# A change to a kernel

A Trainium2 kernel in raw Bass. Each change is traced through the code before it is run; then its result is given, and at the end why.

## The inputs

The reference program's inputs, by name, type and shape:

~~~text
x: float32 [12500, 64]
src: int32 [200000]
dst: int32 [200000]
edge_attr_64: float32 [200000, 64]
edge_weight1: float32 [200000, 1]
L0_gnn_We1: float32 [64, 64]
L0_gnn_be1: float32 [64]
L0_gnn_We2: float32 [64, 64]
L0_gnn_be2: float32 [64]
L0_gnn_Wn1: float32 [128, 128]
L0_gnn_bn1: float32 [128]
L0_gnn_Wn2: float32 [128, 64]
L0_gnn_bn2: float32 [64]
L0_gnn_Ws1: float32 [64, 64]
L0_gnn_bs1: float32 [64]
L0_gnn_Ws2: float32 [64, 64]
L0_gnn_bs2: float32 [64]
~~~

## The kernel

This version passes the check below. Parts that the changes do not touch are left out, as marked.

~~~python
from contextlib import ExitStack
import numpy as np
import concourse.bass as bass
from concourse import mybir
from concourse.alu_op_type import AluOpType as ALU
F32 = mybir.dt.float32
BF16 = mybir.dt.bfloat16
I32 = mybir.dt.int32
U8 = mybir.dt.uint8
ACT = mybir.ActivationFunctionType
AX_X = mybir.AxisListType.X
LN2 = float(np.log(2.0))
P = 128
PAIR = 2 * P
QUAD = 2 * PAIR
HALF = 64
W = 46
RING = 4
ARING = 16
EPS = 1e-5
SHARES = 2
# ... lines 22 to 27 left out
ROWS_TURN = (12, 8, 12, 12, 8, 12, 12, 8, 12, 12, 8, 12)
HAND = 8
ROWS_FIRST = tuple(sum(ROWS_TURN[:n]) for n in range(len(ROWS_TURN)))
# ... lines 31 to 34 left out
def steps(eng, first, last, peel, unroll, body, tail=0):
# ... lines 36 to 50 left out
def gnn_layer(nc, x, src, dst, edge_attr, dist, We1, be1, We2, be2, Wn1, bn1, Wn2, bn2,
              Ws1, bs1, Ws2, bs2, out):
    N, D = x.shape
    E = src.shape[0]
    F = 2 * D
    assert D == 64 and F == P and N > P
    PB = 125
    GN = 4 * PB
# ... lines 59 to 65 stand in the diff
    SB += SB % 2
    NQ = -(-E // QUAD)
    FULL = E // QUAD
    REM = E - FULL * QUAD
    REMP = REM - PAIR
    assert FULL == NQ - 1 and REMP > 0 and PAIR % REMP == 0 and REMP % 64 == 0
    NT = 4 * NQ
    RG = -(-NQ // P)
    RL = NQ - (RG - 1) * P
    assert RG > 1 and RL > 1
    ROW_QUADS = [ROWS0 + ROWS_EVERY * i for i in range(ROWS_N)]
# ... lines 77 to 91 stand in the diff
        return P if g < RG - 1 else RL
    with ExitStack() as ctx:
        ctx.enter_context(nc.allow_non_contiguous_dma(reason="small tables"))
        def sb(name, shape, dt=F32):
            return ctx.enter_context(nc.sbuf_tensor(name, shape, dt))
# ... lines 97 to 99 left out
        b_tab = nc.dram_tensor("b_tab", (N, F), F32, kind="Internal").ap()
# ... lines 101 to 115 left out
        ws1 = sb("ws1", [P, D])
# ... lines 117 to 120 left out
        ws2d = sb("ws2d", [P, 2, D])
# ... lines 122 to 124 left out
        bs1c = sb("bs1c", [P, 1])
# ... lines 126 to 131 left out
        rows_d = sb("rows_d", [P, RG, QUAD])
        rel_u8 = sb("rel_u8", [P, RG, QUAD], U8)
        dmin = sb("dmin", [P, RG, 2])
# ... lines 135 to 140 stand in the diff
        w_all = sb("w_all", [1, NQ * 2], I32)
        wb_all = sb("wb_all", [1, NQ * 2], I32)
        srcT = sb("srcT", [P, NT], I32)
# ... lines 144 to 148 left out
        acc = sb("acc", [P, SB * P])
        xs = sb("xs", [P, NB, D])
# ... lines 151 to 153 left out
        share = sb("share", [P, SHARES, 4, F])
# ... lines 155 to 169 left out
        dst_i = rows_d[:, :, :].rearrange("p g e -> p (g e)")[:, 0:NT].bitcast(I32)
        row_at = rows_i[0:1, :, :, :].rearrange("p a g e -> p (a g e)")[:, 0:ROWS_N * P]
        gen_flat = sb("gen_flat", [P, 10 * P])
# ... lines 173 to 181 stand in the diff
        ps_xe, ps_s = ps[:, 4, :], ps[:, 7, :]
        ps_hg = [ps[:, 6, :], ps[:, 5, :]]
        ps_t = [ps[:, 4, 0:2 * PB], ps[:, 5, 0:2 * PB]]
        ps_sh = [ps[0:PB, 0:2, 0:2 * F], ps[0:PB, 2:4, 0:2 * F]]
        ps_iota = ps_s[:, 3 * P:3 * P + W]
        ps_lt = ps[:, 0:2, 3 * P:3 * P + PB]
# ... lines 188 to 195 stand in the diff
        ld_soon = sem("ld_soon")
        ld_dst, ld_dist, ld_wn, ld_w, ld_bd, ld_b = (sem(n) for n in (
            "ld_dst", "ld_dist", "ld_wn", "ld_w", "ld_bd", "ld_b"))
# ... lines 199 to 206 left out
        sh_st = [sem(f"sh_st{k}") for k in range(SHARES)]
        xg_b, lt_mm, lt_e, ls_mm, ls_b = (sem(n) for n in ("xg_b", "lt_mm", "lt_e", "ls_mm", "ls_b"))
        s_ea = {k: sem(f"s_ea{k}") for k in range(0, RING, 2)}
        s_ga = [sem(f"s_ga{k}") for k in range(ARING)]
        s_bw = {k: sem(f"s_bw{k}") for k in range(0, BRING, 2)}
        s_rel = {k: sem(f"s_rel{k}") for k in range(0, RING, 2)}
        xe_t, xe_e, oht_b, oh_b, z_mm, z_abs, z_exp, z_ln, hid_b, hg_mm, gc_b, msg_b, sc_mm, flushed = (
# ... lines 214 to 222 left out
        x_sum, x_two, xc_ready = sem("x_sum"), sem("x_two"), sem("xc_ready")
        h_mm, h_abs, h_relu, h_exp, h_ln, h_b, y_mm, y_add, y_sq, y_sum, y_out, s_out = (sem(n) for n in (
            "h_mm", "h_abs", "h_relu", "h_exp", "h_ln", "h_b", "y_mm", "y_add", "y_sq", "y_sum", "y_out", "s_out"))
        v_eps, v_ln, r_exp, r_sq, r_cor, r_ready = (sem(n) for n in ("v_eps", "v_ln", "r_exp", "r_sq", "r_cor", "r_ready"))
        block = ctx.enter_context(nc.Block())
        def row(v):
            return v.rearrange("(a f) -> a f", a=1)
        def col(v):
            return v.rearrange("(f a) -> f a", a=1)
# ... lines 232 to 237 stand in the diff
        def _(sp):
            def load_tail(t, to, done):
                sp.dma_start(to[0:RL - 1, RG - 1, :],
# ... lines 241 to 274 left out
            def load_bw(q, v, firsts):
                if reached(q, BRING):
                    sp.wait_ge(z_mm, q - (BRING - 2))
                for n, first in enumerate(firsts):
                    sp.dma_start(bw[n % 2 * HALF:n % 2 * HALF + W, v + n // 2, :].bitcast(U8),
                                 b_bytes[bass.ds(first, W * F * 4)].rearrange("(r b) -> r b", b=F * 4)).then_inc(s_bw[v], 16)
            def load_rows(q):
# ... lines 282 to 289 left out
                first, n = ROWS_FIRST[turn], ROWS_TURN[turn]
# ... lines 291 to 296 left out
            def hand_rows(q):
                i, off = divmod(q - (ROWS0 - 4), ROWS_EVERY)
                if 0 <= i < ROWS_N and off == 0:
                    quad = ROW_QUADS[i]
                    sp.wait_ge(s_stage[i % 2], P * 16 * (i // 2 + 1))
                    sp.wait_ge(xe_t, quad - (ARING - 1))
                    sp.dma_start(ga[:, quad % ARING, 1, 1, :], stage[:, i % 2, :]).then_inc(handed, 16)
# ... lines 304 to 309 stand in the diff
            load_x(0)
            for q in range(0, RING, 2):
                load_ea(q, q)
# ... lines 313 to 317 left out
            def store_share(g, slot):
                if isinstance(g, int) and g < SHARES:
                    sp.wait_ge(sh_act, g + 1)
# ... lines 321 to 326 stand in the diff
                sp.wait_ge(sh_st[slot], half * 16 + 16)
            for g in range(SHARES):
                store_share(g, g)
# ... lines 330 to 334 left out
            def fast_step(q, v):
                if v % 2:
                    return
                u = v % RING
                n = 1 if isinstance(q, int) and q == NQ - 1 else 2
                if v % 4 == 0:
                    m = min(4, NQ - q)
                    _, starts[0:2 * m] = nc.values_load_multi_w_load_instructions(
                        wb_all[0:1, bass.ds(q * 2, 2 * m)], engines=(mybir.EngineType.SP,), min_val=0, max_val=(N - W) * F * 4,
                        skip_runtime_bounds_check_because=IN_RANGE)
                firsts = starts[v % 4 * 2:v % 4 * 2 + 2 * n]
                load_rel(q, u)
                load_bw(q, v, firsts)
                if reached(q, RING):
                    load_ea(q, u)
                load_rows(q)
                hand_rows(q)
# ... lines 352 to 360 left out
            def store(g):
                sp.wait_ge(y_out, g + 1)
                rows = out[bass.ds(g * GN, GN), :].rearrange("(p b) d -> p (b d)", b=4)
                sp.dma_start(rows, xs[0:PB, bass.ds(g * 4, 4), :].rearrange("p b d -> p (b d)")).then_inc(s_out, 16)
# ... lines 365 to 373 left out
            with sp.Else():
                sp.sem_inc(handed, (ROWS0 - ARING) // HAND * 16)
# ... lines 376 to 382 left out
                for q in range(BRING, NQ):
                    if q in X_STEP:
                        load_x(X_STEP[q])
                    stored, made, node = (q - 12) // 4, (q - 7) // 4, (q - (ahead + STEPS - 1)) // STEPS
                    if q % 4 == 0 and 1 <= stored < NG:
                        share_stored(stored // 2, stored % 2)
                    fast_step(q, q % BRING)
                    if q % 4 == 3 and SHARES <= made < NG:
# ... lines 391 to 399 stand in the diff
            pool.wait_ge(consts, 1)
            pool.affine_select(out=ident[:, :], in_=ident[:, :], compare_op=ALU.not_equal, fill=1.0,
# ... lines 402 to 410 left out
            def fast_step(q):
                if q == 0:
                    pool.wait_ge(ld_soon, 16)
                if q == SOON:
                    pool.wait_ge(row_e, 1)
                if q >= P and q % P == 0:
                    pool.wait_ge(row_e, 2 * RG + q // P + 1)
                if q >= ARING:
                    pool.wait_ge(xe_t, q - (ARING - 1))
                to, idx, done = ga[:, q % ARING], srcT[:, 4 * q:4 * q + 4], s_ga[q % ARING]
                if q in ROW_QUADS:
                    gather(to, idx, 0, done)
                    gather(to, idx, 1, done)
                    gather(to, idx, 2, done, 32)
                else:
                    gather_rows(to, idx, done)
# ... lines 427 to 445 left out
        def _(pe):
            pe.wait_ge(consts, 2)
            def transpose_rows(k, g, n):
                rows = rows_of(g)
                if n >= 2:
                    pe.wait_ge(row_e, n - 1)
                for t in range(4):
                    first = (t // 2) * PAIR + t % 2
                    mm = pe.transpose(ps[:, 6 + n % 2, t * P:t * P + rows],
                                      rows_f[k][0:rows, g, first:first + PAIR - 1:2], ident[0:rows, 0:rows])
                mm.then_inc(row_t, 1)
            def turn(g):
                pe.wait_ge(ld_x[0], 16)
                for h in range(2):
                    mm = pe.transpose(ps_t[g % 2][:, h * PB:(h + 1) * PB],
                                      xs[0:PB, 4 * g + 2 * h:4 * g + 2 * h + 2, :].rearrange("p c d -> p (c d)"),
                                      ident[0:PB, 0:PB])
                mm.then_inc(t_mm, 1)
            def shares(g):
                pe.wait_ge(t_e, g + 1)
                for h in range(2):
                    for c in range(2):
                        half = slice(c * D, (c + 1) * D)
                        mm = pe.matmul(ps_sh[g % 2][:, c, h * F:(h + 1) * F], xT[half, g % 2, h, :], wn1[half, 1, :],
                                       start=True, stop=True)
                mm.then_inc(sh_mm, 1)
# ... lines 472 to 474 left out
            pe.transpose(ps[0:1, 5, 0:P], spanmax[:, 0:1], ident[:, :]).then_inc(span_t, 1)
# ... lines 476 to 500 left out
            for hg in ps_hg:
                mm = pe.matmul(hg, ident[:, :], bsum[:, :, :, :].rearrange("p h k d -> p (h k d)"), start=True, stop=True)
# ... lines 503 to 505 left out
            def transposes(q, v):
# ... lines 507 to 509 left out
                if v % HAND == 0 and reached(q, ARING):
                    pe.wait_ge(handed, q * (16 // HAND) - (16 // HAND * ARING - 16))
# ... lines 512 to 515 left out
                for j in range(2):
                    mm = pe.transpose(ps_xe[:, PAIR + j * P:PAIR + (j + 1) * P],
                                      ga[:, v, j, :, :].rearrange("p k d -> p (k d)"), ident[:, :])
                mm.then_inc(xe_t, 1)
            def gates_in(u, slot):
                for j in range(2):
                    half = slice(j * D, (j + 1) * D)
                    for k in range(2):
                        mm = pe.matmul(ps[k * D:(k + 1) * D, 2 * (u % 2) + j, PAIR:PAIR + P], we1[half, :],
                                       xe[half, slot, 0, k * P:(k + 1) * P], start=True, stop=True)
                return mm
            def share_turn(s):
                pe.wait_ge(xg_b, s)
                for h in range(2):
                    mm = pe.transpose(ps_lt[:, h, :], xg[0:PB, 2 * h:2 * h + 2, :].rearrange("p c d -> p (c d)"),
                                      ident[0:PB, 0:PB])
                mm.then_inc(lt_mm, 4)
            def share_half(s, h):
                pe.wait_ge(lt_e, s - (2 * h + 1))
                for c in range(2):
                    half = slice(c * D, (c + 1) * D)
                    mm = pe.matmul(ps_lsh[:, c, :], xT[half, 0, h, :], wn1[half, 1, :], start=True, stop=True,
                                   skip_group_check=True)
                mm.then_inc(ls_mm, 2)
# ... lines 540 to 544 left out
            def front(q, v, node=None, share_off=None):
                u, b = v % RING, v % BRING
                pe.wait_ge(xe_e, q + 1)
                if reached(q, 2):
                    pe.wait_ge(hid_b, q - 1)
                pe.wait_ge(oht_b, q + 1)
                pe.wait_ge(s_bw[b - b % 2], per_ring(q, b, BRING, 64) - (32 if isinstance(q, int) and q == NQ - 1 else 0))
                for end in range(2):
                    for k in range(2):
                        half = slice(k * D, (k + 1) * D)
                        near = slice(k * HALF, k * HALF + W)
                        weights, rows = (wn1[half, 0, :], xe[half, u, 1, :]) if end == 0 else (bw[near, b, :], ohT[near, u % 2, :])
                        pe.matmul(ps[:, 2 * (u % 2) + k, 0:PAIR], weights, rows,
                                  start=(end == 0), stop=(end == 1), skip_group_check=True)
                if node is not None:
                    node_step(q, *node)
                if share_off is not None:
                    share_step(q, share_off)
                gates_in(u, u).then_inc(z_mm, 1)
            def mid(q, u, hg):
                pe.wait_ge(hid_b, q + 1)
                pe.wait_ge(filled, q + 1)
                for t in range(4):
                    pe.matmul(hg[:, t * D:(t + 1) * D], hid[:, u % 2, t * P:(t + 1) * P], wn2[:, :],
                              start=False, stop=False, skip_group_check=True)
                gates = hg[:, PAIR:2 * PAIR].rearrange("p (k j d) -> p k j d", k=2, j=2)
                for j in range(2):
                    mm = pe.matmul(gates[:, :, j, :], hid[:, u % 2, QUAD + j * P:QUAD + (j + 1) * P],
                                   we2[:, :].rearrange("p (k d) -> p k d", k=2),
                                   start=False, stop=(j == 1), skip_group_check=True)
                mm.then_inc(hg_mm, 1)
            def back(q, u, sums=ps_s):
                pe.wait_ge(oh_b, q + 1 if isinstance(q, int) and q == NQ - 1 else q + 2)
                pe.wait_ge(msg_b, q + 1)
                if reached(q, 1) and sums is ps_s:
                    pe.wait_ge(flushed, q)
                for j in range(2):
                    for k in range(2):
                        mm = pe.matmul(sums[k * D:(k + 1) * D, 0:W], msg[:, u % 2, 2 * k + j, :],
                                       oh[:, u, 2 * k + j, :], start=(j == 0), stop=(j == 1))
                mm.then_inc(sc_mm, 1)
            def node_hidden(g, hidden_units=ps_h):
                sums = acc[:, bass.ds(g * GN, GN)].rearrange("f (p b) -> f b p", b=4)
                for h in range(2):
                    for c in range(2):
                        mm = pe.matmul(hidden_units[:, c, :], ws1d[:, h, :, :].rearrange("f i d -> f (i d)"), sums[:, 2 * h + c, :],
                                       start=(h == 0), stop=(h == 1), skip_group_check=True)
                mm.then_inc(h_mm, 1)
            def node_out(g, y=ps_y):
                pe.wait_ge(h_b, g + 1)
                if reached(g, 1):
                    pe.wait_ge(y_add, g)
                for c in range(2):
# ... lines 598 to 603 stand in the diff
                    node_hidden(g)
                if off == 3:
                    node_out(g)
            def fast_step(s, v, node=None, share_off=None):
                known = isinstance(s, int)
                u = v % RING
                if known and s == 0:
                    transposes(0, 0)
                    transposes(1, 1)
                if not known or s < NQ:
                    front(s, v, node, share_off)
                if not known or s + 2 < NQ:
                    transposes(s + 2, (v + 2) % ARING)
                if not known or s >= 3:
                    back(s - 3, (u - 3) % RING)
                if not known or 1 <= s <= NQ:
                    mid(s - 1, (u - 1) % RING, ps_hg[(u - 1) % 2])
            def general_step(q, u):
                pe.wait_ge(s_ea[u - u % 2], per_ring(q, u, RING, 16) + (16 if isinstance(q, int) and q == NQ - 1 else 0))
# ... lines 623 to 627 left out
                for end in range(2):
                    for j in range(2):
                        mm = pe.transpose(ps[:, 4 + end, PAIR + j * P:PAIR + (j + 1) * P],
                                          ga[:, end, j, :, :].rearrange("p k d -> p (k d)"), ident[:, :])
                mm.then_inc(xe_t, 1)
# ... lines 633 to 642 left out
                with pe.Fori(0, SB // 2) as b:
                    for k in range(2):
# ... lines 645 to 647 left out
                        for t in range(4):
                            mm = pe.matmul(ps_s[0:D, 0:P], msg[:, u % 2, t, :], gen_oh[:, k, t, :],
                                           start=(t == 0), stop=(t == 3))
                        mm.then_inc(g_mm[k], 1)
            general = general_of(pe)
# ... lines 653 to 661 stand in the diff
                for s in range(SHARE0, ARING):
                    fast_step(s, s, None, s % 4)
                with pe.Fori(ARING, SHARE1 - ARING + 1, ARING) as s:
                    for u in range(ARING):
                        fast_step(s + u, u, None, u % 4)
                steps(pe, SHARE1, NODE0, 0, ARING, fast_step)
# ... lines 668 to 690 stand in the diff
            def evacuate_rows(to, g, n):
                act.wait_ge(row_t, n + 1)
                rows = rows_of(g)
                tv = to[:, 4 * P * g:4 * (P * g + rows)].rearrange("p (r t) -> p t r", t=4)
                pv = ps[:, 6 + n % 2, :].rearrange("p (t r) -> p t r", t=4)[:, :, 0:rows]
# ... lines 696 to 709 left out
            for h in range(2):
                half = slice(h * D, (h + 1) * D)
                act.dma_start(be1c[half, :], col(be1)).then_inc(ld_w, 16)
                act.dma_start(bs1c[half, :], col(bs1)).then_inc(ld_w, 16)
                act.dma_start(ws1[half, :], Ws1).then_inc(ld_w, 16)
# ... lines 715 to 722 left out
            for h in range(2):
                ins = act.activation(iota_p[h * HALF:(h + 1) * HALF, :], iota_pi[h * HALF:(h + 1) * HALF, :], ACT.Copy,
                                     bias=float(-HALF * h))
# ... lines 726 to 748 left out
            for r in range(RG):
                tv, pv = evacuate_rows(cutT, r, RG + 1 + r)
                act.activation(tv, pv, ACT.Sigmoid, bias=cutb[:, 0:1], scale=-5.0).then_inc(row_e, 1)
# ... lines 752 to 762 left out
            def sizes(q, u):
# ... lines 764 to 769 left out
                act.activation(lg[:, u % 2, QUAD:QUAD + PAIR].rearrange("p (j e) -> p j e", j=2), z[:, :, PAIR:PAIR + P],
                               ACT.Abs, bias=be1c[:, 0:1]).then_inc(z_abs, 1)
            def exps(q, u):
                act.wait_ge(z_abs, q + 1)
                act.activation(lg[:, u % 2, :], lg[:, u % 2, :], ACT.Exp, scale=-1.0).then_inc(z_exp, 1)
            def logs(q, u):
                act.wait_ge(z_exp, q + 1)
                act.activation(lg[:, u % 2, :], lg[:, u % 2, :], ACT.Ln, bias=1.0).then_inc(z_ln, 1)
            def fill(q, hg, ring):
                if reached(q, ring):
                    act.wait_ge(msg_b, q - (ring - 1))
                act.copy(hg, bsum[:, :, :, :].rearrange("p h k d -> p (h k d)")).then_inc(filled, 1)
            def share_rows(s):
                act.copy(xg[0:PB, :, :], xs[0:PB, bass.ds(s + 2 - SHARE0 + 4 * SHARES, 4), :]).then_inc(xg_b, 4)
# ... lines 784 to 786 left out
            def fast_step(q, u, node=None, share_off=None):
                if isinstance(q, int) and q == 0:
                    evacuate(0, 0)
                    evacuate(1, 1)
                sizes(q, u)
                if share_off == 0:
                    share_turned(q)
                if node is not None and node[1] == 0:
                    node_sizes(node[0])
                if not isinstance(q, int) or q + 2 < NQ:
                    evacuate(q + 2, (u + 2) % RING)
                exps(q, u)
                fill(q, ps_hg[u % 2], 2)
                logs(q, u)
                if share_off == 2:
                    share_rows(q)
                if node is not None:
                    node_step(*node)
            def general_step(q, u):
                act.wait_ge(xe_t, q + 1)
                act.copy(xe[:, 0, :, :].rearrange("p h e -> p (h e)"), ps_xe[:, :])
                act.copy(xe[:, 1, 1, :], ps[:, 5, PAIR:2 * PAIR]).then_inc(xe_e, 1)
# ... lines 809 to 812 left out
            def node_sizes(g, z=ps_h):
                act.wait_ge(h_mm, g + 1)
                act.activation(lgn[:, :].rearrange("p (c n) -> p c n", c=2), z, ACT.Abs, bias=bs1c[:, 0:1]).then_inc(h_abs, 1)
                act.activation(reln[:, :].rearrange("p (c n) -> p c n", c=2), z, ACT.Relu, bias=bs1c[:, 0:1]).then_inc(h_relu, 1)
            def node_log(g):
                act.wait_ge(h_abs, g + 1)
                act.activation(lgn[:, :], lgn[:, :], ACT.Exp, scale=-1.0).then_inc(h_exp, 1)
                act.wait_ge(h_exp, g + 1)
                act.activation(lgn[:, :], lgn[:, :], ACT.Ln, bias=1.0).then_inc(h_ln, 1)
            def node_square(g):
# ... lines 823 to 832 stand in the diff
                if off == 5:
                    node_square(g)
                if off == 6:
                    node_root(g)
# ... lines 837 to 847 stand in the diff
                        act.wait_ge(ld_x[1], 16)
                    fast_step(s, s % RING, None, s % 4 if s >= 2 else None)
                for n in range(2, NS):
                    act.wait_ge(ld_x[n], 16)
                    with act.Fori(4 * X_GROUPS[n] - 8, 4 * X_GROUPS[n + 1] - 11, 4) as s:
                        for u in range(4):
                            fast_step(s + u, u, None, u)
                for s in range(SHARE1 - 4, SHARE1):
                    fast_step(s, s % RING, None, 0 if s % 4 == 0 else None)
                steps(act, SHARE1, NODE0, 0, RING, fast_step)
# ... lines 858 to 883 stand in the diff
            def link(ins):
                chain[0] += 1
                ins.then_inc(dve_chain, 1)
                dve.wait_ge(dve_chain, chain[0])
            dve.memset(rows_i[:, 1, RG - 1, :], N - 1).then_inc(rows_filled, 1)
            dve.memset(cutb[:, :], 17.5)
            dve.memset(epsb[:, :], EPS)
# ... lines 891 to 898 left out
            link(dve.tensor_copy(quad_f[:, :], iota_pi[:, :]))
            for g in range(RG):
                past = P * g - (NODE0 - BACK)
# ... lines 902 to 908 stand in the diff
            link(ins)
            link(dve.tensor_scalar(lim_b[:, :], lim_b[:, :], float(GN * SHARES - W - (W - 1)), None, ALU.max))
            dve.wait_ge(ld_dst, 16 * N_DST)
            link(dve.tensor_copy(rows_f[1][:, :, :], rows_i[:, 1, :, :]))
            drows = rows_f[1][:, :, :].rearrange("p g (k e) -> p g k e", k=2)
            dve.tensor_reduce(dmax[:, :, 0, :], drows, AX_X, ALU.max)
            link(dve.tensor_reduce(dmin[:, :, :], drows, AX_X, ALU.min))
            link(dve.tensor_scalar(dmin[:, :, :], dmin[:, :, :], float(N - W), None, ALU.min))
            dve.tensor_copy(w_i[:, :, :], dmin[:, :, :]).then_inc(w_ready, 1)
            dve.tensor_scalar(wb_i[:, :, :], dmin[:, :, :], float(F * 4), None, ALU.mult).then_inc(wb_ready, 1)
# ... lines 919 to 934 left out
            dve.tensor_scalar(flag_i[0:1, 0:1], flagf[0:1, 0:1], W - 0.5, None, ALU.is_gt).then_inc(flag_ready, 1)
# ... lines 936 to 980 left out
            def one_hot(q, u):
                if reached(q, 2):
                    dve.wait_ge(sc_mm, q - 1)
                dve.tensor_tensor(oh[:, u, :, :], ps_iota.unsqueeze(1).broadcast_to([P, 4, W]),
                                  relT[:, quad_cols(q)].unsqueeze(2).broadcast_to([P, 4, W]), ALU.is_equal).then_inc(oh_b, 1)
# ... lines 986 to 1014 left out
            def flush(q, at, sums=ps_s):
# ... lines 1016 to 1019 left out
                for k in range(2):
                    half = slice(k * D, (k + 1) * D)
                    ins = dve.tensor_tensor(acc[half, bass.ds(firsts[k], W)], acc[half, bass.ds(firsts[k], W)],
                                            sums[half, 0:W], ALU.add)
                ins.then_inc(flushed, 1)
            def share_half(s, g, half, slot, h):
                dve.wait_ge(ls_mm, s - SHARE0)
                if h == 0:
                    dve.wait_ge(sh_st[slot], half * 16)
                dve.tensor_copy(share[0:PB, slot, 2 * h:2 * h + 2, :], ps_lsh).then_inc(ls_b, 2)
            def fast_step(s, u, node=None, shares=None, at=None):
                known = isinstance(s, int)
                if known and s == 0:
                    pick(0, 0)
                    pick(1, 1)
                if shares is not None:
                    dve.wait_ge(z_ln, s)
                    share_half(s, *shares)
                if node is not None and node[1] == 4:
                    dve.wait_ge(z_ln, s)
                    node_add(node[0])
                if not known or 1 <= s <= NQ:
                    hidden(s - 1, (u - 1) % RING)
                if not known or 2 <= s <= NQ + 1:
                    message(s - 2, (u - 2) % RING, ps_hg[(u - 2) % 2])
                if node is not None:
                    node_step(*node)
                if not known or s + 2 < NQ:
                    pick(s + 2, (u + 2) % RING)
                if not known or 1 <= s <= NQ:
                    one_hot(s - 1, (u - 1) % RING)
                if not known or s >= 3:
                    if at is None or at == 0:
                        load_places(s - 3, 1 if at is None else RING)
                    flush(s - 3, at or 0)
            ACC3 = -(-SB * P // 3)
            def center(k):
                dve.tensor_reduce(xmean[0:PB, bass.ds(k * 4, 4)], xs[0:PB, bass.ds(k * 4, 4), :], AX_X,
                                  ALU.add).then_inc(x_sum, 1)
                dve.wait_ge(x_sum, k + 1)
                dve.scalar_tensor_tensor(out=xs[0:PB, bass.ds(k * 4, 4), :], in0=xs[0:PB, bass.ds(k * 4, 4), :],
                                         scalar=2.0, in1=bs2r[0:PB, :].unsqueeze(1).broadcast_to([PB, 4, D]),
                                         op0=ALU.mult, op1=ALU.add).then_inc(x_two, 1)
                dve.wait_ge(x_two, k + 1)
                dve.scalar_tensor_tensor(
                    out=xs[0:PB, bass.ds(k * 4, 4), :],
                    in0=xmean[0:PB, bass.ds(k * 4, 4)].unsqueeze(2).broadcast_to([PB, 4, D]),
                    scalar=-2.0 / D, in1=xs[0:PB, bass.ds(k * 4, 4), :], op0=ALU.mult, op1=ALU.add).then_inc(xc_ready, 1)
            def general_step(q, u):
# ... lines 1069 to 1072 left out
                with dve.Fori(0, SB // 2) as b:
                    for k in range(2):
# ... lines 1075 to 1084 left out
                        dve.tensor_tensor(acc[0:D, cols], acc[0:D, cols], ps_s[0:D, 0:P],
                                          ALU.add).then_inc(g_add[k], 1)
                dve.memset(flagf[0:1, 1:2], 0.0).then_inc(flushed, 1)
            def node_hidden(g):
                dve.wait_ge(h_relu, g + 1)
                dve.wait_ge(h_ln, g + 1)
                dve.tensor_tensor(hidn[:, :], reln[:, :], lgn[:, :], ALU.add).then_inc(h_b, 1)
            def node_add(g, y=ps_y):
                dve.wait_ge(y_mm, g + 1)
                dve.wait_ge(xc_ready, g + 1)
                rows = xs[0:PB, bass.ds(g * 4, 4), :].rearrange("p (h c) d -> p c h d", c=2)
                dve.tensor_tensor(rows, y.rearrange("p c (h d) -> p c h d", h=2), rows, ALU.add).then_inc(y_add, 1)
            def node_sum(g):
                dve.wait_ge(y_sq, g + 1)
                dve.tensor_reduce(svar[0:PB, :], sq[0:PB, :, :], AX_X, ALU.add).then_inc(y_sum, 1)
                dve.wait_ge(y_sum, g + 1)
                dve.tensor_scalar(veps[0:PB, :], svar[0:PB, :], 1.0 / D, EPS, ALU.mult, ALU.add).then_inc(v_eps, 1)
            def node_scale(g):
                y, a, c = rstd[0:PB, :], rsq[0:PB, :], rcor[0:PB, :]
                dve.wait_ge(r_exp, g + 1)
                dve.scalar_tensor_tensor(out=a, in0=y, scalar=-0.5, in1=y, op0=ALU.mult, op1=ALU.mult).then_inc(r_sq, 1)
                dve.wait_ge(r_sq, g + 1)
                dve.wait_ge(v_eps, g + 1)
                dve.tensor_tensor(c, a, veps[0:PB, :], ALU.mult).then_inc(r_cor, 1)
                dve.wait_ge(r_cor, g + 1)
                dve.scalar_tensor_tensor(out=a, in0=c, scalar=1.5, in1=y, op0=ALU.add, op1=ALU.mult).then_inc(r_ready, 1)
# ... lines 1111 to 1116 stand in the diff
                if off == 6:
                    node_sum(g)
                if off == 7:
                    node_scale(g)
            dve.wait_ge(w_loaded, 32)
            general = general_of(dve)
            with dve.If(general):
                dve.memset(acc[:, :], 0.0).then_inc(acc_zeroed, 1)
# ... lines 1125 to 1127 left out
                for k in range(2):
                    dve.tensor_tensor(dstT.rearrange("p (q k j) -> p q k j", k=2, j=2)[:, :, k],
                                      relT[:, :].rearrange("p (q k j) -> p q k j", k=2, j=2)[:, :, k],
                                      w_bc.rearrange("p (q c) -> p q c", c=2)[:, :, k:k + 1].broadcast_to([P, NQ, 2]),
                                      ALU.add).then_inc(g_dst, 1)
                dve.wait_ge(g_dst, 2)
                dve.tensor_copy(dst_i, dstT).then_inc(g_dst, 1)
                dve.memset(flagf[0:1, 1:2], 0.0).then_inc(g_add[1], 1)
                steps(dve, 0, NQ, RING, RING, general_step, tail=1)
                for n in range(NS):
# ... lines 1138 to 1148 stand in the diff
                        dve.wait_ge(acc_zeroed, 3)
                    fast_step(s, s)
                    if s < 3:
                        dve.memset(acc[:, s * ACC3:min((s + 1) * ACC3, SB * P)], 0.0).then_inc(acc_zeroed, 1)
                def four_steps(k, half, slot, last, this):
# ... lines 1154 to 1163 left out
                dve.tensor_scalar(row_at, row_at, float(D * 4), None, ALU.mult).then_inc(row_ready, 1)
# ... lines 1165 to 1169 left out
                steps(dve, (NG + 1) * RING, NODE0, 0, RING,
                      lambda s, u: fast_step(s, u, at=None if isinstance(s, int) else u))
                with dve.Fori(0, EARLY) as g:
                    for u in range(STEPS):
                        fast_step(g * STEPS + (NODE0 + u), (NODE0 + u) % RING, (g, u), None, u % RING)
                for s in range(TAIL0, NQ):
                    fast_step(s, s % RING, group_at(s))
                load_places(NQ - 3, 3)
                message(NQ - 2, (NQ - 2) % RING, ps_hg[(NQ - 2) % 2])
# ... lines 1179 to 1195 stand in the diff
    import numpy as _np
    import concourse.bacc as _bacc
    from concourse import mybir as _mybir
# ... lines 1199 to 1210 left out
~~~

## The check

Each version is built for the chip and then run in the instruction-level simulator with its race detector on. The run must end, and the outputs must be finite and agree with the reference within bounds. A version can fail by a data race, a semaphore race, a deadlock, NaN or inf, wrong values, a read of memory that it has not written, or a refusal by the build. The simulator fills memory that was never written with NaN and refuses most reads of bytes that still belong to an earlier tile. The race detector takes semaphore waits and drains, with what follows from them, as order. Queue order serves between TensorE's matmuls and transposes, except in the row-tile case below; on another engine it does not order a compute instruction's write after an earlier compute instruction's read, whatever the distance. It also counts as data races, when nothing orders them, two engines on one PSUM bank and 32-partition quadrant, reads included; two matmuls from different row tiles of one tiling mode into one bank and quadrant; and two Pool instructions in which different Q7 cores both read or both write the same 16 partitions, the cores being counted from each operand's start partition. A wait on an engine's compute instruction covers its earlier compute instructions. Most reads of SBUF or PSUM bytes last written under another tensor's name are refused, padding included.

## Change 1, to the kernel above

~~~diff
--- before.py
+++ after.py
@@ -59,7 +59,7 @@
     NG = N // GN
     NB = 4 * NG
     assert NG * GN == N
-    X_GROUPS = [0, 2, 6, 10, 14, 18, 22, NG]
+    X_GROUPS = [0, 2, 6, 10, 14, 18, 22, NG - 1, NG]
     NS = len(X_GROUPS) - 1
     X_STEP = {4 * X_GROUPS[n] - 16: n for n in range(2, NS)}
     SB = -(-N // P)
@@ -77,15 +77,19 @@
     assert sum(ROWS_TURN) == P and all(n % 4 == 0 for n in ROWS_TURN) and 2 * len(ROWS_TURN) == ROWS_EVERY
     assert ROWS0 % HAND == 0 and ROWS_EVERY % HAND == 0 and ROWS0 >= ROWS_EVERY and ROW_QUADS[-1] < NQ - 4
     STEPS = 8
-    NODE0 = 206
+    NODE0 = 198
     BACK = 4
     EARLY = NG - 3
     TAIL0 = NODE0 + STEPS * EARLY
-    assert NODE0 % 2 == 0 and EARLY % 2 == 0 and TAIL0 + STEPS < NQ < TAIL0 + STEPS + 3
+    assert NODE0 % 2 == 0 and EARLY % 2 == 0 and TAIL0 + 2 * STEPS == NQ - 1
     SHARE0 = 4
     SHARE1 = SHARE0 + 4 * (NG - SHARES)
     LATE = 16
     assert SHARES == 2 and SHARE0 % 4 == 0 and SHARE1 % ARING == 0 and SHARE1 < NODE0
+    LAST = NG - 1
+    TAIL1 = TAIL0 + STEPS
+    PIECES = ((0, 3), (3, 1))
+    DONE = NQ - 3
     def group_at(s):
         return EARLY + (s - TAIL0) // STEPS, (s - TAIL0) % STEPS
     def rows_of(g):
@@ -135,6 +139,7 @@
         dmax = sb("dmax", [P, RG, 3, 2])
         lim = sb("lim", [P, RG])
         lim_b = sb("lim_b", [P, RG])
+        late = sb("late", [P, 1])
         quad_f = sb("quad_f", [P, 1])
         w_i = sb("w_i", [P, RG, 2], I32)
         wb_i = sb("wb_i", [P, RG, 2], I32)
@@ -173,9 +178,12 @@
         gen_oh = gen_flat[:, 0:8 * P].rearrange("p (k t w) -> p k t w", k=2, w=P)
         gen_idx = gen_flat[:, 8 * P:8 * P + 8].bitcast(I32)
         gen_rel = gen_flat[:, 9 * P:9 * P + 8].rearrange("p (k t) -> p k t", k=2)
-        lgn = sb("lgn", [P, 2 * PB])
-        reln = sb("reln", [P, 2 * PB])
-        hidn = sb("hidn", [P, 2 * PB])
+        lgn3 = sb("lgn3", [P, 3 * PB])
+        lgn = lgn3[:, 0:2 * PB]
+        reln3 = sb("reln3", [P, 3 * PB])
+        reln = reln3[:, 0:2 * PB]
+        hidn3 = sb("hidn3", [P, 3 * PB])
+        hidn = hidn3[:, 0:2 * PB]
         sq = sb("sq", [P, 4, D])
         svar, veps, lvar, rstd, rsq, rcor = (sb(n, [P, 4]) for n in ("svar", "veps", "lvar", "rstd", "rsq", "rcor"))
         ps = ctx.enter_context(nc.psum_tensor("ps", [P, 8, 512], F32))
@@ -188,8 +196,8 @@
         ps_lsh = ps[0:PB, 2:4, 3 * P:4 * P]
         ps_h = ps[:, 0:2, 3 * P:3 * P + PB]
         ps_y = ps[0:PB, 2:4, 3 * P:4 * P]
-        ps_h_end = ps[:, 2:4, 3 * P:3 * P + PB]
-        ps_y_end = ps[0:PB, 0:2, 3 * P:4 * P]
+        ps_h_last = ps[0:D, 3, 0:3 * PB]
+        ps_y_last = [ps[0:PB, 2, 0:3 * D], ps[0:PB, 1, 0:D]]
         ps_s_end = ps[:, 4, :]
         ld_src = [sem(f"ld_src{k}") for k in range(2)]
         ld_x = [sem(f"ld_x{k}") for k in range(NS)]
@@ -232,6 +240,11 @@
         def general_of(eng):
             eng.wait_ge(flag_ready, 1)
             return eng.value_load(flag_i[0:1, 0:1], min_val=0, max_val=1)
+        LAST0 = PB // 15 * 15
+        def store_last(eng, p0, p1):
+            eng.wait_ge(y_out, NG)
+            eng.dma_start(out[LAST * GN:NG * GN, :].rearrange("(b p) d -> p b d", p=PB)[p0:p1],
+                          xs[p0:p1, LAST * 4:NG * 4, :]).then_inc(s_out, 16)
         N_DST = 4
         XCOLS = 3 * RG
         @block.sync
@@ -304,6 +317,10 @@
                 if q > ROWS0 and q % HAND == 0 and q not in ROW_QUADS:
                     sp.sem_inc(handed, 16)
             def load_x(n):
+                if X_GROUPS[n] == LAST:
+                    sp.dma_start(xs[0:PB, LAST * 4:NG * 4, :],
+                                 x[LAST * GN:NG * GN, :].rearrange("(b p) d -> p b d", p=PB)).then_inc(ld_x[n], 16)
+                    return
                 some = slice(X_GROUPS[n], X_GROUPS[n + 1])
                 sp.dma_start(xs[0:PB, :, :].rearrange("p (g b) d -> p g (b d)", b=4)[:, some, :],
                              x.rearrange("(g p b) d -> p g (b d)", p=PB, b=4)[:, some, :]).then_inc(ld_x[n], 16)
@@ -321,6 +338,10 @@
                     sp.wait_ge(sh_dve, g + 1)
                 else:
                     sp.wait_ge(ls_b, (g - SHARES) * 4 + 4)
+                if isinstance(g, int) and g == LAST:
+                    sp.dma_start(b_tab[g * GN:NG * GN, :].rearrange("(b p) f -> p b f", p=PB),
+                                 share[0:PB, slot, :, :]).then_inc(sh_st[slot], 16)
+                    return
                 sp.dma_start(b_tab[bass.ds(g * GN, GN), :].rearrange("(p b) f -> p (b f)", b=4),
                              share[0:PB, slot, :, :].rearrange("p b f -> p (b f)")).then_inc(sh_st[slot], 16)
             def share_stored(half, slot):
@@ -391,9 +412,10 @@
                         store_share(made, made % 2)
                     if q % STEPS == (ahead - 1) % STEPS and 0 <= node < EARLY:
                         store(node)
-            for g in range(EARLY, NG):
+            for g in range(EARLY, LAST):
                 store(g)
-            sp.wait_ge(s_out, 16 * NG)
+            store_last(sp, 0, LAST0)
+            sp.wait_ge(s_out, 16 * (NG + 1))
         @block.gpsimd
         def _(pool):
             pool.memset(ident[:, :], 0.0).then_inc(consts, 1)
@@ -598,6 +620,17 @@
                     mm = pe.matmul(y[:, c, :], hidn[:, c * PB:(c + 1) * PB],
                                    ws2d[:, :, :].rearrange("f h d -> f (h d)"), start=True, stop=True)
                 mm.then_inc(y_mm, 1)
+            def node_hidden_last(i):
+                b0, n = PIECES[i]
+                first = LAST * GN + b0 * PB
+                pe.matmul(ps_h_last[:, 0:n * PB], ws1[:, :], acc[:, first:first + n * PB], start=True, stop=True,
+                          skip_group_check=True).then_inc(h_mm, 1)
+            def node_out_last(i):
+                pe.wait_ge(h_b, LAST + i + 1)
+                for b in range(PIECES[i][1]):
+                    mm = pe.matmul(ps_y_last[i][:, b * D:(b + 1) * D], hidn3[0:D, b * PB:(b + 1) * PB], ws2d[0:D, 0, :],
+                                   start=True, stop=True, skip_group_check=True)
+                mm.then_inc(y_mm, 1)
             def node_step(s, g, off):
                 if off == 0:
                     pe.wait_ge(flushed, s - BACK)
@@ -653,9 +686,13 @@
             with pe.If(general):
                 steps(pe, 0, NQ, RING, RING, general_step, tail=1)
                 pe.wait_ge(flushed, NQ)
-                with pe.Fori(0, NG) as g:
+                with pe.Fori(0, LAST) as g:
                     node_hidden(g)
                     node_out(g)
+                pe.wait_ge(y_add, LAST)
+                for i in range(2):
+                    node_hidden_last(i)
+                    node_out_last(i)
             with pe.Else():
                 for s in range(SHARE0):
                     fast_step(s, s)
@@ -668,23 +705,29 @@
                 with pe.Fori(0, EARLY - 1, 2) as g:
                     for u in range(2 * STEPS):
                         fast_step(g * STEPS + (NODE0 + u), (NODE0 + u) % ARING, (g + u // STEPS, u % STEPS))
-                for s in range(TAIL0, NQ):
-                    front(s, s % ARING, group_at(s) if s < NQ - 1 else None)
-                    if TAIL0 < s < NQ - 1:
+                for s in range(TAIL0, TAIL1):
+                    fast_step(s, s % ARING, group_at(s))
+                for s in range(TAIL1, NQ - 1):
+                    front(s, s % ARING, group_at(s))
+                    if TAIL1 < s:
                         transposes(s + 1, (s + 1) % ARING)
                     back(s - 3, (s - 3) % RING)
+                    if s == NQ - 2:
+                        front(NQ - 1, (NQ - 1) % ARING)
                     mid(s - 1, (s - 1) % RING, ps_hg[(s - 1) % 2])
+                back(NQ - 4, (NQ - 4) % RING)
+                mid(NQ - 2, (NQ - 2) % RING, ps_hg[(NQ - 2) % 2])
                 back(NQ - 3, (NQ - 3) % RING)
-                pe.wait_ge(flushed, NQ - 1 - BACK)
-                node_hidden(NG - 2, ps_h_end)
+                pe.wait_ge(flushed, DONE)
+                node_hidden_last(0)
                 mid(NQ - 1, (NQ - 1) % RING, ps_hg[(NQ - 1) % 2])
                 back(NQ - 2, (NQ - 2) % RING)
-                node_out(NG - 2, ps_y_end)
                 back(NQ - 1, (NQ - 1) % RING, ps_s_end)
                 pe.wait_ge(flushed, NQ)
-                pe.wait_ge(h_relu, NG - 1)
-                node_hidden(NG - 1, ps_h_end)
-                node_out(NG - 1, ps_y_end)
+                pe.wait_ge(h_relu, NG)
+                node_hidden_last(1)
+                node_out_last(0)
+                node_out_last(1)
         @block.scalar
         def _(act):
             act.preload_act_table_set("sigmoid_and_others")
@@ -823,10 +866,26 @@
                 act.wait_ge(y_add, g + 1)
                 act.activation(sq[0:PB, :, :], xs[0:PB, bass.ds(g * 4, 4), :], ACT.Square).then_inc(y_sq, 1)
             def node_root(g):
-                act.wait_ge(y_sum, g + 1)
+                act.wait_ge(y_sum, g + 1 if not isinstance(g, int) or g < LAST else g + 2)
                 act.activation(lvar[0:PB, :], svar[0:PB, :], ACT.Ln, bias=epsb[0:PB, 0:1], scale=1.0 / D).then_inc(v_ln, 1)
                 act.wait_ge(v_ln, g + 1)
                 act.activation(rstd[0:PB, :], lvar[0:PB, :], ACT.Exp, scale=-0.5).then_inc(r_exp, 1)
+            def node_sizes_last(i):
+                n = PIECES[i][1] * PB
+                act.wait_ge(h_mm, LAST + i + 1)
+                act.activation(lgn3[0:D, 0:n], ps_h_last[:, 0:n], ACT.Abs, bias=bs1c[0:D, 0:1]).then_inc(h_abs, 1)
+                act.activation(reln3[0:D, 0:n], ps_h_last[:, 0:n], ACT.Relu, bias=bs1c[0:D, 0:1]).then_inc(h_relu, 1)
+            def node_log_last(i):
+                n = PIECES[i][1] * PB
+                act.wait_ge(h_abs, LAST + i + 1)
+                act.activation(lgn3[0:D, 0:n], lgn3[0:D, 0:n], ACT.Exp, scale=-1.0).then_inc(h_exp, 1)
+                act.wait_ge(h_exp, LAST + i + 1)
+                act.activation(lgn3[0:D, 0:n], lgn3[0:D, 0:n], ACT.Ln, bias=1.0).then_inc(h_ln, 1)
+            def node_square_last(i):
+                b0, n = PIECES[i]
+                act.wait_ge(y_add, LAST + i + 1)
+                act.activation(sq[0:PB, b0:b0 + n, :], xs[0:PB, LAST * 4 + b0:LAST * 4 + b0 + n, :],
+                               ACT.Square).then_inc(y_sq, 1)
             def node_step(g, off):
                 if off == 0:
                     node_log(g)
@@ -837,11 +896,16 @@
             general = general_of(act)
             with act.If(general):
                 steps(act, 0, NQ, RING, RING, general_step, tail=1)
-                with act.Fori(0, NG) as g:
+                with act.Fori(0, LAST) as g:
                     node_sizes(g)
                     node_log(g)
                     node_square(g)
                     node_root(g)
+                for i in range(2):
+                    node_sizes_last(i)
+                    node_log_last(i)
+                    node_square_last(i)
+                node_root(LAST)
             with act.Else():
                 for s in range(ARING):
                     if s == SHARE0 - 2:
@@ -858,26 +922,31 @@
                 with act.Fori(0, EARLY) as g:
                     for u in range(STEPS):
                         fast_step(g * STEPS + (NODE0 + u), (NODE0 + u) % RING, (g, u))
-                for q in range(TAIL0, NQ):
+                for q in range(TAIL0, TAIL1):
+                    fast_step(q, q % RING, group_at(q))
+                for q in range(TAIL1, NQ):
                     node = group_at(q) if q < NQ - 1 else None
                     sizes(q, q % RING)
                     if node is not None and node[1] == 0:
                         node_sizes(node[0])
-                    if TAIL0 < q < NQ - 1:
+                    if TAIL1 < q < NQ - 1:
                         evacuate(q + 1, (q + 1) % RING)
                     exps(q, q % RING)
-                    fill(q, ps_hg[q % 2], 2)
+                    if q < NQ - 1:
+                        fill(q, ps_hg[q % 2], 2)
                     logs(q, q % RING)
+                    if q == NQ - 1:
+                        fill(q, ps_hg[q % 2], 2)
                     if node is not None:
                         node_step(*node)
-                node_sizes(NG - 2, ps_h_end)
-                node_log(NG - 2)
-                node_square(NG - 2)
-                node_sizes(NG - 1, ps_h_end)
-                node_log(NG - 1)
-                node_root(NG - 2)
-                node_square(NG - 1)
-                node_root(NG - 1)
+                node_sizes_last(0)
+                node_log_last(0)
+                node_sizes_last(1)
+                node_log_last(1)
+                node_square_last(0)
+                node_square_last(1)
+                node_root(LAST)
+            store_last(act, LAST0, PB)
         @block.vector
         def _(dve):
             chain = [0]
@@ -902,7 +971,10 @@
                 ins = dve.tensor_scalar(lim[:, g:g + 1], quad_f[:, :], GN / STEPS,
                                         GN / STEPS * past + GN + W - 1.0, ALU.mult, ALU.add)
             link(ins)
-            link(dve.tensor_scalar(lim[:, :], lim[:, :], GN * (NG - 1) + W - 1.0, None, ALU.min))
+            link(dve.tensor_scalar(lim[:, :], lim[:, :], GN * LAST + W - 1.0, None, ALU.min))
+            link(dve.tensor_scalar(late[:, :], quad_f[:, :], DONE - P * (RG - 1) - 0.5, float(PIECES[0][1] * PB),
+                                   ALU.is_gt, ALU.mult))
+            link(dve.tensor_tensor(lim[:, RG - 1:RG], lim[:, RG - 1:RG], late[:, :], ALU.add))
             for g in range(RG):
                 last = GN * (SHARES + 1) + GN / 4 * (P * g - (SHARE0 + LATE + 3)) - W
                 ins = dve.tensor_scalar(lim_b[:, g:g + 1], quad_f[:, :], GN / 4, last - (W - 1.0), ALU.mult, ALU.add)
@@ -1111,6 +1183,24 @@
                 dve.wait_ge(r_ready, g + 1)
                 rows = xs[0:PB, bass.ds(g * 4, 4), :]
                 dve.tensor_tensor(rows, rows, a.unsqueeze(2).broadcast_to([PB, 4, D]), ALU.mult).then_inc(y_out, 1)
+            def node_hidden_last(i):
+                n = PIECES[i][1] * PB
+                dve.wait_ge(h_relu, LAST + i + 1)
+                dve.wait_ge(h_ln, LAST + i + 1)
+                dve.tensor_tensor(hidn3[0:D, 0:n], reln3[0:D, 0:n], lgn3[0:D, 0:n], ALU.add).then_inc(h_b, 1)
+            def node_add_last(i):
+                b0, n = PIECES[i]
+                dve.wait_ge(y_mm, LAST + i + 1)
+                dve.wait_ge(xc_ready, NG)
+                rows = xs[0:PB, LAST * 4 + b0:LAST * 4 + b0 + n, :]
+                dve.tensor_tensor(rows, ps_y_last[i].rearrange("p (b d) -> p b d", d=D), rows, ALU.add).then_inc(y_add, 1)
+            def node_sum_last(i):
+                b0, n = PIECES[i]
+                dve.wait_ge(y_sq, LAST + i + 1)
+                dve.tensor_reduce(svar[0:PB, b0:b0 + n], sq[0:PB, b0:b0 + n, :], AX_X, ALU.add).then_inc(y_sum, 1)
+                if i == 1:
+                    dve.wait_ge(y_sum, NG + 1)
+                    dve.tensor_scalar(veps[0:PB, :], svar[0:PB, :], 1.0 / D, EPS, ALU.mult, ALU.add).then_inc(v_eps, 1)
             def node_step(g, off):
                 if off == 2:
                     node_hidden(g)
@@ -1138,11 +1228,16 @@
                     dve.wait_ge(ld_x[n], 16)
                 for k in range(NG):
                     center(k)
-                with dve.Fori(0, NG) as g:
+                with dve.Fori(0, LAST) as g:
                     node_hidden(g)
                     node_add(g)
                     node_sum(g)
                     node_scale(g)
+                for i in range(2):
+                    node_hidden_last(i)
+                    node_add_last(i)
+                    node_sum_last(i)
+                node_scale(LAST)
             with dve.Else():
                 for s in range(RING):
                     if s == 3:
@@ -1179,17 +1274,16 @@
                 hidden(NQ - 1, (NQ - 1) % RING)
                 one_hot(NQ - 1, (NQ - 1) % RING)
                 flush(NQ - 3, 0)
-                node_hidden(NG - 2)
                 message(NQ - 1, (NQ - 1) % RING, ps_hg[(NQ - 1) % 2])
                 flush(NQ - 2, 1)
+                node_hidden_last(0)
                 flush(NQ - 1, 2, ps_s_end)
-                node_add(NG - 2, ps_y_end)
-                node_sum(NG - 2)
-                node_hidden(NG - 1)
-                node_scale(NG - 2)
-                node_add(NG - 1, ps_y_end)
-                node_sum(NG - 1)
-                node_scale(NG - 1)
+                node_add_last(0)
+                node_hidden_last(1)
+                node_sum_last(0)
+                node_add_last(1)
+                node_sum_last(1)
+                node_scale(LAST)
 _INS = ["x", "src", "dst", "edge_attr_64", "edge_weight1"] + [
     "L0_gnn_" + n for n in ("We1", "be1", "We2", "be2", "Wn1", "bn1", "Wn2", "bn2", "Ws1", "bs1", "Ws2", "bs2")]
 def kernel(**inputs):
~~~

### Trace

1. Hunks in order.
- `X_GROUPS` gains `NG - 1`; one more `ld_x`.
- `NODE0` 198, new assert, `LAST`, `TAIL1`, `PIECES`, `DONE`.
- New `late`.
- `lgn`, `reln`, `hidn` become views of 3*PB tensors.
- `ps_h_last` bank 3 (partitions 0:64, columns 0:375); `ps_y_last` bank 2 (0:192) and bank 1 (0:64).
- `store_last`; `load_x` and `store_share` use a `(b p)` layout for LAST; SP waits `s_out` 16*(NG+1).
- PE: `node_hidden_last`, `node_out_last`, general loop, new tail.
- ACT: `node_root` wait, three `_last` helpers, tail, second store.
- DVE: `lim` with `late`, `_last` helpers, tail.

2. Constants. Old assert: 206+8*EARLY+8 < NQ < 206+8*EARLY+11. New: NQ = 198+8*EARLY+17, which is the old base plus 1, inside the range. EARLY is even, so NG is odd. ACT's unchanged loop ends at 4*X_GROUPS[NS]-11. SHARE1 = 4*NG-4 divisible by 16 and above X group 22 gives NG=25 (SHARE1=96) as the likely value. Then N=12500, EARLY=22, TAIL0=374, TAIL1=382, NQ=391, LAST=24, DONE=388, RG=4, RL=7.

3. The extra X group in ACT's printed loop: `for n in range(2, NS)` with `Fori(4 * X_GROUPS[n] - 8, 4 * X_GROUPS[n + 1] - 11, 4)`. n=6: 80 to 85, starts 80, 84. n=7: 88 to 89, start 88. Coverage 80..91 equals the old 80..89 range, followed by `range(92, 96)`. `share_rows(90)` reads row 90+2-4+8=96, group 24, after `ld_x[7]`. `X_STEP[80]=7`; SP issues the load at q=80 before waits of later quads, and ACT needs it at step 88. No cycle. The body of `four_steps`, where DVE calls `center` in the fast path, is left out. Whether DVE waits for `ld_x[7]` before `center(24)` cannot be seen.

4. Layout. Group 24: xs[p, 96+b] = node 12000+125b+p. The share tile keeps index b, and the new `b_tab` store uses the same `(b p)`. `acc[:, first:first+n*PB]` columns b*125+p match `hidn3[0:D, b*PB:(b+1)*PB]` and rows `LAST*4+b0`. `ws1[:, :]` over 128 partitions sums both acc halves, since `Ws1` is loaded in both. In the general path acc[64:128] stays zero from the memset. Consistent. `store_last` splits 0:120 and 120:125; each adds 16, total 16*(24+2)=416, as waited.

5. PE tail run by hand. s=374..381 run `fast_step` with group 22 and transposes up to 383. s=382 has none, s=383 transposes 384, up to s=389 transposing 390. In the old code TAIL0=382 behaved likewise. Group 23 runs s=382..389, offsets 0..7, complete. At s=389 the order is front(389), transposes(390), back(386), front(390), mid(388). Then back(387), mid(389), back(388), piece 0, mid(390), back(389), back(390).

6. Can front(390) before mid(388) deadlock? It waits `xe_e`≥391, `hid_b`≥389 and `oht_b`≥391. ACT step 389 runs sizes(389), then evacuate(390), which needs transposes(390). hidden(388) is in DVE step 389, ahead of message(387), whose mid(387) came at PE s=388. `oht_b`≥391 comes from pick(390) in DVE step 388. All are producible without mid(388). back(387) needs `oh_b`≥389: one_hot(388) in DVE step 389 waits `sc_mm`≥387, which back(386) gives. No cycle.

7. ACT q=390: fill moved after logs. `fill(390, ps_hg[0], 2)` waits `msg_b`≥389, message(388) in DVE step 390, after mid(388). mid(390) waits `filled`≥391. That closes.

8. Banks of the quads. Quad 389 has u=1, u%2=1, banks 2 and 3. Quad 390 has u%2=0, banks 0 and 1. `ps_h_last` writes bank 3, columns 0:375, over the z of quad 389. Is that z consumed first? mid(389) waits `hid_b`≥390, hidden(389), and precedes piece 0 on PE. hidden(389) follows `z_ln`, as the step's use of logs implies, so ACT's sizes(389) is covered. Group 23's `ps_y` in banks 2:4 is read by node_add at offset 4, DVE step 386, earlier than hidden(389). Ordered.

9. Piece 0 readiness. `flushed`≥388 means quads 0..387 are flushed, and also back(388) waited `flushed`≥388. PE now reads acc[:, 12000:12375] while DVE goes on with flush(388) (after `sc_mm`≥389, back(388)), a read-modify-write of `acc[half, ds(firsts[k], W)]`. Is the window disjoint from 12000:12375? `lim` for quads ≥388 (`quad_f > 388-384-0.5 = 3.5`) rises by 375 to 12375+45. The old `lim` is GN*LAST+W-1, tested in left-out lines, with a flag at W-0.5; this form fits window start ≥ 12375. If sorted dst were spread evenly, about 32 nodes a quad, quad 388 would start near 12500-2.625*32 = 12416, above 12375; the cap N-W=12454 also lies above. If the test fails, the general path runs. Either way no overlap follows from the printed lines.

10. Earlier NODE0. `past = P*g-(NODE0-BACK)` follows the constant. Group g is read at s=198+8g with flushed s-4; quad 370 for g=22 must start at ≥11500; with dst spread evenly it would start at 370*32=11840. Satisfied in that case; if the test fails, the general path runs.

11. Piece 1 reusing bank 3. PE waits `h_relu`≥25: groups 0..23 give 24, piece 0 gives 25. That covers ACT's Abs and Relu reads. It also waits `flushed`≥391. The overwrite is closed.

12. ACT `node_sizes_last(1)` overwrites `lgn3`, `reln3`[0:64, 0:125], which DVE `node_hidden_last(0)` reads. ACT waits only `h_mm`≥26. Is that increment after DVE's read? The piece 1 matmul follows `flushed`≥391, from flush(390). DVE order is flush(389), `node_hidden_last(0)`, flush(390). A wait on an engine's compute instruction covers its earlier compute instructions. Closed. For piece 0, ACT's writes follow `h_mm`≥25, after `flushed`≥388, after DVE node_hidden(23) at step 384. Fine.

13. `hidn3`. DVE `node_hidden_last(0)` overwrites what node_out(23) read; `h_relu`≥25 follows a later PE matmul. `node_hidden_last(1)` overwrites hidn3[0:64, 0:125], read by node_out_last(0); DVE's `node_add_last(0)` waits `y_mm`≥25 first. Closed.

14. `ps_y_last`. Piece 0 writes bank 2 from PE; ACT works on bank 3, DVE read bank 2 long before. Piece 1 writes bank 1, z of quad 390, after mid(390)'s `hid_b`≥391. Row tiles: node_out_last uses 64 rows from partition 0; earlier bank 1 writes by row tile 64 (k=1) are ordered through the `hid_b` waits. Bank 3 likewise.

15. `sq`, `svar`. square_last(0) writes sq[0:3] after `y_add`≥25, from DVE after node_sum(23) in step 388. square_last(1) writes sq[3:4], disjoint from reduce(0). node_sum_last(0) writes svar, read by ACT node_root(23); `y_sq`≥25 covers it. `y_sum` 26 for root; `v_eps`, `v_ln`, `r_exp` reach 25. The veps write follows node_scale(23) reads, ordered through its own `r_cor` wait. node_root(LAST) writes rstd after `y_sum`≥26, later on DVE than node_scale(23).

16. General path: `y_add`≥24 guards bank 3; node_hidden_last(1) follows node_out_last(0)'s `h_b` wait, covering `h_relu`. ACT sizes_last(1) follows `y_add`≥25. Sound.

17. Semaphore shape: `s_out` from two queues is waited only at its total in the printed lines. `late` chain is linked. SBUF grows 1.5 KB.

18. No certain fault is found. The riskiest accesses are the `lgn3` overwrite, closed by `pe.wait_ge(flushed, NQ)` with flush(390) after `node_hidden_last(0)`, and the acc read under `lim`. The unseen body of `four_steps` remains a small risk. The forecast is a pass.

Verdict before the run: it passes the check (chance of passing: 72 in 100).

### Result

The version passed the check.

## Why change 1 passed

A near version failed with a data race:

~~~text
PsumBankConflict: PSUM bank conflict (core 0): DVE READ(ps) and the earlier PE WRITE(ps) both use PSUM bank 3, partitions 0-31, and nothing orders them: the earlier instruction is PE instruction #161303 and engine DVE is only synchronized with PE instructions through #161302.
Prior Instruction I-15369 :  PE Matmult out=[dt.float32@ps_set+1536:[[4096, 64], [1, 375]]] in=[dt.float32@acc_set+12000:[[12544, 128], [1, 375]], dt.float32@ws1_set:[[64, 128], [1, 64]]] start_tensor_calc=True stop_tensor_calc=True tile_size=(128, 64) tile_position=(0, 0)  update:S[h_mm]++1
[cut]
~~~

From that version to this one:

~~~diff
--- before.py
+++ after.py
@@ -690,4 +690,5 @@
                     node_hidden(g)
                     node_out(g)
+                pe.wait_ge(y_add, LAST)
                 for i in range(2):
                     node_hidden_last(i)
~~~

The weakest place is the seam in the general path between the loop `pe.Fori(0, LAST)` and the new last group. `node_out(23)` writes `ps_y = ps[0:PB, 2:4, 3 * P:4 * P]`, banks 2 and 3, which DVE's `node_add(23)` reads after `y_mm`. PE's next instruction, `node_hidden_last(0)`, writes `ps_h_last = ps[0:D, 3, 0:3 * PB]` and holds no wait of its own.

Columns 0:375 and 384:512 are disjoint. The check's rule, also stated in the Trainium skill, "PSUM — Partial Sum Buffer", is that two engines collide per bank and quadrant whatever the columns.

`pe.wait_ge(y_add, LAST)` closes this: `y_add` reaches 24 only when `node_add(23)` completes. Before the change none was needed there, because `node_hidden` wrote `ps_h` in banks 0 and 1, and `node_out` waits on `y_add` itself.

The near version lacks that line. Its message names I-15369 with output `ps_set+1536` (3*512, bank 3), 64 by 375, reading `acc_set+12000` (24*500), which is `node_hidden_last(0)`. DVE is synchronized through #161302, one short of #161303, which fits a `y_mm` wait on the last matmul of `node_out(23)`. The DVE read is not named; it is likely `node_add(23)`. Behaviour on the chip: not run.

The trace in hindsight. Step 16 decided it: "`y_add`≥24 guards bank 3" is the line the near version lacks, though step 18 left it out of the riskiest accesses. Step 2's guess NG=25 agrees with the message: `acc_set+12000` is 24*500, and 12544 is 98*128. Step 3 (`center` waits), step 8 (`hidden` following `z_ln`) and step 9 (the `lim` test) rested on left-out lines; steps 9 and 10 also guessed at sorted `dst` and quad positions. The pass settles these only for the paths that the simulated inputs execute. The near run shows that the check reaches the general path.

To carry over. When a change gives a matmul a new PSUM tile, list on every branch, the fallback included, the last access, read or write, of each other engine to that bank and quadrant, even at disjoint columns. Then find the wait that TensorE passes after each such access.
